# A change to a kernel

A Trainium2 kernel in raw Bass. Each change is traced through the code before it is run; then its result is given, and at the end why.

## The inputs

From the reference program:

~~~python
kernel_name = 'mk_decoder_postln_d2_seqx_r8_8e0897'
~~~

The reference program's inputs, by name, type and shape:

~~~text
x: float32 [4, 256, 256]
ctx_512: float32 [4, 512, 64]
L0_attn_Wq: float32 [256, 256]
L0_attn_Wk: float32 [256, 256]
L0_attn_Wv: float32 [256, 256]
L0_attn_Wo: float32 [256, 256]
L0_xattn_Wq: float32 [2048, 256]
L0_xattn_w_kc_q: float32 [16, 128, 192]
L0_xattn_w_kc_kv: float32 [16, 128, 64]
L0_xattn_W_qr: float32 [16, 192, 64]
L0_xattn_W_kr: float32 [16, 64, 64]
L0_xattn_Wo: float32 [256, 2048]
L0_ffn_gate_w: float32 [8, 256]
L0_ffn_w13: float32 [8, 512, 256]
L0_ffn_w2: float32 [8, 256, 256]
L0_ffn_sw1: float32 [256, 256]
L0_ffn_sw2: float32 [256, 256]
L0_ffn_sw3: float32 [256, 256]
L0_ffn_expert_bias: float32 [8]
L1_attn_w_qkv: float32 [768, 256]
L1_attn_q_norm_w: float32 [256]
L1_attn_k_norm_w: float32 [256]
L1_attn_w_o: float32 [256, 256]
L1_xattn_Wq: float32 [2048, 256]
L1_xattn_w_kc_q: float32 [16, 128, 192]
L1_xattn_w_kc_kv: float32 [16, 128, 64]
L1_xattn_W_qr: float32 [16, 192, 64]
L1_xattn_W_kr: float32 [16, 64, 64]
L1_xattn_Wo: float32 [256, 2048]
L1_ffn_gate_w: float32 [32, 256]
L1_ffn_Wg: float32 [32, 256, 96]
L1_ffn_Wu: float32 [32, 256, 96]
L1_ffn_Wd: float32 [32, 96, 256]
L1_ffn_cWg: float32 [16, 256, 128]
L1_ffn_cWu: float32 [16, 256, 128]
L1_ffn_cWd: float32 [16, 128, 256]
~~~

## The kernel

This version passes the check below. Parts that the changes do not touch are left out, as marked.

~~~python
from contextlib import ExitStack
import numpy as np
import concourse.bass as bass
from concourse import mybir
F32 = mybir.dt.float32
F32R = mybir.dt.float32r
BF16 = mybir.dt.bfloat16
I32 = mybir.dt.int32
U32 = mybir.dt.uint32
ALU = mybir.AluOpType
ACT = mybir.ActivationFunctionType
AX = mybir.AxisListType
P = 128
B, S, D = 4, 256, 256
NT = B * S // P
DC = D // P
# ... lines 17 to 23 left out
NH1, HD1, WIN = 16, 16, 128
E1, I1, C1, IC1 = 32, 96, 16, 128
HB = (E1 * I1 + C1 * IC1) // 512
LN_EPS, RMS_EPS = 1e-5, 1e-6
STAGES = 6
DEV = []
def program(nc, a, out):
    ctx = ExitStack()
    with ctx:
        rounded_buffers = {}
        def rat(kb, n):
            if (kb, n) not in rounded_buffers:
                with nc.sbuf_tensor(f"below_rounded{len(rounded_buffers)}", [P, int(kb * 256)], F32), \
                        nc.sbuf_tensor(f"rounded_at_{int(kb * 1024)}_{n}", [P, n], F32R) as t:
                    rounded_buffers[kb, n] = t[:, :]
            return rounded_buffers[kb, n]
        with nc.sbuf_tensor("mem", [P, 204 * 256], F32) as mem:
            pass
        ps = [ctx.enter_context(nc.psum_tensor(f"ps{i}", [P, 512], F32)) for i in range(8)]
        def sem(name):
            return ctx.enter_context(nc.semaphore(name))
        def at(kb, n, dt=F32, pattern=None, **k):
            words = n if dt != BF16 else n // 2
            v = mem[:, int(kb * 256):int(kb * 256) + words]
            v = v if dt == F32 else v.bitcast(dt)
            return v.rearrange(pattern, **k) if pattern else v
        X = at(0, NT * D, pattern="p (t d) -> p t d", t=NT)
        XT = at(8, DC * B * S, pattern="p (c s) -> p c s", c=DC)
        ident = at(16, P)
        identb = at(16.5, P, BF16)
        small = at(17, 7 * 256)
        KV = at(24, B * KC * 2 * DK, pattern="p (n c d) -> p n c d", c=2, d=DK)
        KH, KL = ([rat(kb + 2 * b, L) for b in range(B)] for kb in (32, 192))
        QS = [rat(40 + 2 * h, B * S // 2) for h in range(H)]
        PW = at(72, NPAIR * D, pattern="p (g n) -> p g n", g=NPAIR)
        PR = [at(kb, L) for kb in (80, 82, 84, 86, 200, 202)]
        SB = [0, 1, 2, 7]
        CT = [at(kb, NPAIR * B * S, pattern="p (g s) -> p g s", g=NPAIR) for kb in (144, 136)]
        PT = [at(88 + 8 * i, 4 * 2 * S, pattern="p (k h s) -> p k h s", k=KC, h=2) for i in range(2)]
        AR = 104
        cols = [0]
        def col(n):
            cols[0] += n
            return small[:, cols[0] - n:cols[0]]
        stats, aggr = col(6), col(2 * NT).rearrange("p (t c) -> p t c", c=2)
        vareps, rstd, mhalf = col(NT), col(NT), col(1)
        nmax, esum, rinv = col(8), col(8), col(8)
        ld = {}
        def load(eng, name, dst, src):
            ld[name] = sem("ld_" + name) if name not in ld else ld[name]
            eng.dma_start(dst, src).then_inc(ld[name], 16)
        def declare(*names):
            for n in names:
                ld[n] = sem("ld_" + n)
        declare("x", "xT", "a0qk", "a0v", "a0o", "kv", "kvtab", "ident", "x0fold", "x0proj")
        s_identb = sem("identb_ready")
        s_const = sem("const_ready")
        o_ready, y_added, var_ready, rstd_ready = sem("out_ready"), sem("y_added"), sem("var_ready"), sem("rstd_ready")
        xn_ready, xTp_ready, xT_ready = sem("xn_ready"), sem("xTp_ready"), sem("xT_ready")
        dve_step, act_step, pool_step = sem("dve_step"), sem("act_step"), sem("pool_step")
# ... lines 84 to 88 left out
        a0_qk, a0_qk_ev, a0_v, a0_v_ev = sem("a0_qk"), sem("a0_qk_ev"), sem("a0_v"), sem("a0_v_ev")
        a0_s, a0_max, a0_exp, a0_nrm = sem("a0_scores"), sem("a0_max"), sem("a0_exp"), sem("a0_normed")
        a0_t, a0_t_ev, a0_av, a0_o_ev = sem("a0_probsT"), sem("a0_probsT_ev"), sem("a0_av"), sem("a0_out_ev")
        kv_rot, kvt_mm, kvt_hi, kvt_ev = sem("kv_rotated"), sem("kvT_psum"), sem("kvT_high"), sem("kvT_ready")
        fold_mm, fold_ev = sem("fold_psum"), sem("fold_ready")
        x_q, x_qhi, x_qlo, x_rope = sem("q_psum"), sem("q_high"), sem("q_low"), sem("q_rotated")
        x_s, x_max, x_exp, x_nrm = sem("scores"), sem("neg_max"), sem("probs"), sem("probs_normed")
        x_rec, x_t, x_tev_a, x_tev_d = sem("sum_recip"), sem("probsT_psum"), sem("probsT_even"), sem("probsT_odd")
        x_pv, x_ctx = sem("context_psum"), sem("context_ready")
        s_out = sem("out_stored")
        raw_ld = [sem(f"raw_loaded{i}") for i in range(3)]
        q_a, q_c, q_d = sem("q_exponents"), sem("q_rounded"), sem("q_clipped")
        declare("sw", "sw2", "gate", "route", "a1w", "a1tab", "a1n", "x1proj", "x1fold", "x1q", "x1tab")
        f_log, f_sig, f_hot = sem("f_logits"), sem("f_scores"), sem("f_onehots")
        f_wt, f_wt_ev = sem("f_wT_psum"), sem("f_wT_ready")
        f_up, f_silu, f_sh = sem("f_shared_psum"), sem("f_shared_silu"), sem("f_shared_ready")
        f_mr, f_mr_ev, f_qt, f_qt_ev = sem("f_mask_psum"), sem("f_mask_ready"), sem("f_tokT_psum"), sem("f_tokT_ready")
        f_qm, f_h, f_hs, f_hh = sem("f_masked_ready"), sem("f_hidden_psum"), sem("f_hidden_silu"), sem("f_hidden_ready")
        f_ht, f_ht_ev, f_hm = sem("f_hidT_psum"), sem("f_hidT_ready"), sem("f_hid_masked")
# ... lines 108 to 115 stand in the diff
        e_xlo, e_whi, e_wlo, e_t_hi = sem("e_tokens_low"), sem("e_weights_high"), sem("e_weights_low"), sem("e_actT_high")
        ring_ld = [sem(f"ring_loaded{i}") for i in range(4)]
        e_gu, e_silu, e_a, e_t, e_t_ev, e_dn = sem("e_up"), sem("e_silu"), sem("e_act"), sem("e_actT"), sem("e_actT_ready"), sem("e_down")
        wqk = at(AR, DC * 512, pattern="p (c n) -> p c n", c=DC)
        wv0 = at(AR + 4, DC * D, pattern="p (c n) -> p c n", c=DC)
        wo0 = at(AR + 6, DC * D, pattern="p (c n) -> p c n", c=DC)
        qk = at(40, NT * 512, pattern="p (t n) -> p t n", t=NT)
        vT = at(56, DC * B * S, pattern="p (c s) -> p c s", c=DC)
        oT0 = at(64, DC * B * S, pattern="p (c s) -> p c s", c=DC)
        A0 = [at(80 + 2 * i, DC * D, pattern="p (m f) -> p m f", m=DC) for i in range(2)]
        AT0 = [at(84 + 2 * i, DC * D, pattern="p (c e) -> p c e", c=DC) for i in range(2)]
        a0nm, a0sum, a0rec = (col(2 * B).rearrange("p (b m) -> p b m", m=2) for _ in range(3))
        SC0 = float(1.0 / np.sqrt(8))
# ... lines 129 to 152 left out
        mrow = at(40, 2 * E0 * B * S, BF16, "p (m s) -> p m s", m=2 * E0)
        q8 = at(72, 2 * NT * D, BF16, "p (s t d) -> p s t d", s=4, t=4)
        qT8 = at(94, 2 * DC * B * S, BF16, "p (s c t) -> p s c t", s=4, c=DC)
        shT = at(86, 2 * B * S, pattern="p (m s) -> p m s", m=2)
        QM = [at(160 + 16 * i, E0 * DC * 512, BF16, "p (e c s) -> p e c s", e=E0, c=DC) for i in range(2)]
        HM = [at(kb, E0 * DC * 512, BF16, "p (e c s) -> p e c s", e=E0, c=DC) for kb in (112, 160, 176, 136)]
# ... lines 159 to 162 left out
        gate0, gate1 = col(DC * E0).rearrange("p (c e) -> p c e", c=DC), col(DC * E1).rearrange("p (c e) -> p c e", c=DC)
        iota, bias0 = col(E1), col(E0)
        blkP, blkS = ([col(16) for _ in range(2)] for _ in range(2))
        blkC, blkN = ([col(8).bitcast(BF16) for _ in range(2)] for _ in range(2))
        score0, choice0 = (col(NT * E0).rearrange("p (t e) -> p t e", e=E0) for _ in range(2))
        max0 = col(NT * 8).rearrange("p (t e) -> p t e", e=8)
        idx0 = col(NT * 8).bitcast(U32).rearrange("p (t e) -> p t e", e=8)
        pick0 = col(NT * 4).rearrange("p (t k) -> p t k", k=4)
        hot0 = col(2 * NT * E0).rearrange("p (j t e) -> p j t e", j=2, t=NT)
        hot0b = col(NT * E0).bitcast(BF16).rearrange("p (j t e) -> p j t e", j=2, t=NT)
        prod0 = col(2 * NT * E0).rearrange("p (j t e) -> p j t e", j=2, t=NT)
        top0 = col(2 * NT).rearrange("p (j t) -> p j t", j=2)
        den0 = col(NT)
        wqkv = at(128, DC * 3 * D, pattern="p (c n) -> p c n", c=DC)
        wo1 = at(134, DC * D, pattern="p (c n) -> p c n", c=DC)
        nw1 = at(84, 2 * D, pattern="p (a n) -> p a n", a=2)
        rope1 = at(102, 2 * 2 * HD1, pattern="p (a q d) -> p a q d", a=2, q=2)
# ... lines 180 to 201 stand in the diff
        wo_1 = at(168, H * D, pattern="p (h n) -> p h n", h=H)
        wqr_1 = at(184, H * DQ, pattern="p (h q) -> p h q", h=H)
        wkr_1 = at(196, H * DK, pattern="p (h d) -> p h d", h=H)
        W2 = at(104, 2 * NPAIR * 3 * DK, pattern="p (v g c d) -> p v g c d", v=2, g=NPAIR, c=3)
        AQ = at(168, DC * H * DQ, pattern="p (c n) -> p c n", c=DC)
        qtab = at(128, 2 * 3 * S, pattern="p (v c s) -> p v c s", v=2, c=3)
# ... lines 208 to 213 left out
        abTh, abTl = ([rat(48 + 2 * i + 6 * v, 512) for i in range(3)] for v in range(2))
        XTh, XTl = (rat(24 + 8 * v, DC * B * S).rearrange("p (c s) -> p c s", c=DC) for v in range(2))
        WH, WL = [168, 60, 84], [180, 72, 136]
        WPIECE = 3
        def wpart(bufs, n, piece):
            size = 2 * BLOCKS[n % NB][0]
            return rat(bufs[n % 3] + 4 * piece, size)
# ... lines 221 to 228 left out
        def _(sp):
# ... lines 230 to 232 left out
            load(sp, "x", X, a["x"])
            load(sp, "ident", ident, a["ident"])
# ... lines 235 to 261 left out
            load(sp, "a1tab", mask1, a["a1_mask"])
# ... lines 263 to 271 left out
            def fin():
                for t in range(NT):
                    sp.wait_ge(xn_ready, NT * (STAGES - 1) + t + 1)
                    sp.dma_start(out[:, t, :], X[:, t, :]).then_inc(s_out, 16)
# ... lines 276 to 294 left out
            for t in range(NT):
                sp.wait_ge(xn_ready, NT * (STAGES - 1) + t + 1)
                sp.dma_start(out[:, t, :], X[:, t, :]).then_inc(s_out, 16)
            sp.wait_ge(s_out, 16 * NT)
        @block.tensor
        def _(pe):
# ... lines 301 to 320 left out
            def channel_attention():
# ... lines 322 to 370 left out
                pe.wait_ge(ld["ident"], 16)
# ... lines 372 to 456 left out
            def cross_attention(lay, first, end):
                u0, g0 = UNITS * lay, UNITS // 4 * lay
                for i in range(first, end + 8):
                    if i < end:
# ... lines 461 to 465 left out
                        g, qt, hh = i // 4, i // 2 % 2, i % 2
# ... lines 467 to 500 left out
            def experts_layer0():
# ... lines 502 to 543 left out
                def token_transposes(s):
# ... lines 545 to 550 left out
                    for t in range(4):
                        for c in range(DC):
                            mm = pe.transpose(dst[:, c, t * P:(t + 1) * P], q8[:, s, t, c * P:(c + 1) * P], identb)
                    mm.then_inc(f_qt, 1)
                def hidden_transposes(s):
# ... lines 556 to 559 left out
                    for t in range(4):
                        for c in range(2):
                            mm = pe.transpose(dst[:, c, t * P:(t + 1) * P], q8[:, s, t, c * P:(c + 1) * P], identb)
# ... lines 563 to 593 left out
            def window_attention():
                pe.wait_ge(ld["a1w"], 32)
                def transposes(t):
# ... lines 597 to 599 left out
                    for a2 in range(2):
                        for c in range(4):
                            mm = pe.transpose(ps[4 + 2 * (t % 2) + a2][:, c * P:(c + 1) * P],
                                              qp[t % 2][:, 16 * a2 + 4 * c:16 * a2 + 4 * c + 4, :].rearrange("p h d -> p (h d)"), ident)
                    mm.then_inc(a1_tp, 1)
                for t in range(NT):
                    pe.wait_ge(xT_ready, 2 * NT + t + 1)
                    if t >= 2:
                        pe.wait_ge(a1_qh, t - 1)
                        pe.wait_ge(a1_v, t - 1)
# ... lines 610 to 612 left out
                    for c in range(DC):
                        mm = pe.matmul(ps[2 * (t % 2) + 1][:, 0:D], XT[:, c, t * P:(t + 1) * P], wqkv[:, c, 512:768],
                                       start=c == 0, stop=c == DC - 1)
                    mm.then_inc(a1_qkv, 1)
                    if t >= 2:
# ... lines 618 to 633 stand in the diff
                            pe.wait_ge(a1_tev, NT)
# ... lines 635 to 689 stand in the diff
                    mm = pe.matmul(bank, aT1[:, c, t * P:(t + 1) * P], wo1[:, c, :], start=c == 0, stop=c == DC - 1)
                return mm
            def fold_layer1():
                f = [FOLDS0]
                def bank():
                    pe.wait_ge(fold_ev, f[0] - 1)
                    f[0] += 1
# ... lines 697 to 703 stand in the diff
                    for v in range(2):
                        dst, r = bank(), slice(64 * v, 64 * v + 64)
                        for p in range(2):
                            h = 2 * (2 * g + p)
                            o = 3 * DK * p
                            for rows, c, hd, q0, n in ((0, 0, h, 0, P), (0, 1, h, P, 64), (64, 1, h + 1, 0, 64), (0, 2, h + 1, 64, P)):
                                mm = pe.matmul(dst[rows:rows + n, o + c * DK:o + (c + 1) * DK], wqr_1[r, hd, q0:q0 + n],
# ... lines 711 to 759 left out
            def experts_layer1():
# ... lines 761 to 766 left out
                for w in range(UF + 2):
# ... lines 768 to 795 left out
                    if 0 <= j < UF:
# ... lines 797 to 806 left out
                        for c in range(wd // P):
                            ah, al = abTh[j % 3][:, c * P:(c + 1) * P], abTl[j % 3][:, c * P:(c + 1) * P]
                            pe.matmul(dst, ah, wh[:, c, :], start=k == 0 and c == 0 and tt % 2 == 0, stop=False,
                                      skip_group_check=True)
                            pe.matmul(dst, ah, wl[:, c, :], start=False, stop=False, skip_group_check=True)
                            mm = pe.matmul(dst, al, wh[:, c, :], start=False, stop=k == NB - 1 and c == wd // P - 1,
                                           skip_group_check=True)
# ... lines 814 to 843 left out
        def _(dve):
            def step(ins):
                link(dve, dve_step, "dve", ins)
            def output_and_layernorm(n):
                def normalise(t):
                    g = NT * n + t
                    dve.wait_ge(rstd_ready, g + 1)
                    dve.tensor_scalar(X[:, t, :], X[:, t, :], aggr[:, t, 0:1], rstd[:, t:t + 1],
                                      ALU.subtract, ALU.mult).then_inc(xn_ready, 1)
                for t in range(NT):
# ... lines 854 to 857 left out
                    dve.tensor_tensor(X[:, t, :], ps[2 + t % 2][:, 0:D], X[:, t, :], ALU.add).then_inc(y_added, 1)
# ... lines 859 to 865 left out
            def channel_attention():
# ... lines 867 to 869 left out
                def neg_max(b):
# ... lines 871 to 873 left out
                    dve.tensor_scalar(a0nm[:, b, :], a0nm[:, b, :], SC0, None, ALU.mult).then_inc(a0_max, 1)
# ... lines 875 to 886 left out
            def context_transposed(lay):
                for b in range(B):
# ... lines 889 to 892 left out
                    dve.tensor_tensor(KL[b], ps[6 + b % 2][:, :], KH[b].bitcast(F32), ALU.subtract).then_inc(kvt_ev, 1)
# ... lines 894 to 918 left out
            def cross_attention(lay, first, end):
                u0, g0 = UNITS * lay, UNITS // 4 * lay
                for i in range(first, end + 4):
# ... lines 922 to 929 left out
                    if first <= r < end:
                        dve.wait_ge(x_exp, u0 + r + 1)
                        dve.reciprocal(rinv[:, r % 8:r % 8 + 1], esum[:, r % 8:r % 8 + 1]).then_inc(x_rec, 1)
# ... lines 933 to 940 left out
                    if lay == 0:
                        k, part = i // 5, i % 5
# ... lines 943 to 974 left out
            def experts_layer0():
                dve.wait_ge(ld["route"], 32)
                dve.wait_ge(f_sig, 1)
                bias = bias0.unsqueeze(1).to_broadcast([P, NT, E0])
# ... lines 979 to 996 left out
                step(dve.tensor_scalar(den0, den0, 1e-20, None, ALU.add))
                step(dve.reciprocal(den0, den0))
                step(dve.tensor_tensor(top0, top0, den0.unsqueeze(1).to_broadcast([P, 2, NT]), ALU.mult))
                def shared(k):
                    m, h = k // 2, k % 2
                    dve.wait_ge(f_silu, k + 1)
                    dve.tensor_tensor(shT[:, m, h * 512:(h + 1) * 512], ps[2 * (k % 2) + 1][:, :], sg0[k % 2], ALU.mult)\
# ... lines 1004 to 1006 left out
                for n in range(9):
                    k = NW8 + n
                    if n < 8:
# ... lines 1010 to 1013 left out
                        for t in range(2):
                            last = dve.tensor_scalar(rawq[k % 2][:, t * D:(t + 1) * D], X[:, t0 + t, :],
                                                     top0[:, j, t0 + t:t0 + t + 1], None, ALU.mult)
# ... lines 1017 to 1022 left out
                def masked(s):
# ... lines 1024 to 1029 left out
                    for e in range(E0):
                        last = dve.tensor_tensor(QM[s % 2][:, e, :, :], qT8[:, s, :, :],
                                                 mrow[:, j * E0 + e:j * E0 + e + 1, h * 512:(h + 1) * 512].to_broadcast([P, DC, 512]),
                                                 ALU.mult)
                    last.then_inc(f_qm, 1)
                def hidden_masked(s):
# ... lines 1036 to 1038 left out
                    for e in range(E0):
                        last = dve.tensor_tensor(HM[s][:, e, :, :], qT8[:, s, :, :],
                                                 mrow[:, j * E0 + e:j * E0 + e + 1, h * 512:(h + 1) * 512].to_broadcast([P, DC, 512]),
                                                 ALU.mult)
# ... lines 1043 to 1046 left out
                for w in range(16):
# ... lines 1048 to 1051 left out
                    dve.tensor_tensor(rawq[k % 2][:, (w % 2) * D:(w % 2 + 1) * D], ps[w % 2][:, D:2 * D], sg0[w % 2][:, 0:D],
                                      ALU.mult).then_inc(f_hh, 1)
# ... lines 1054 to 1062 left out
                    if w == 13:
                        hidden_masked(0)
                for s in range(1, 4):
                    hidden_masked(s)
            def window_attention():
# ... lines 1068 to 1075 stand in the diff
                    for a2 in range(2):
                        last = dve.scalar_tensor_tensor(qh[t % 2][:, a2 * D:(a2 + 1) * D], ps[2 * (t % 2)][:, a2 * D:(a2 + 1) * D],
                                                        rs1[:, t, a2:a2 + 1], nw1[:, a2, :], ALU.mult, ALU.mult)
                    last.then_inc(a1_qh, 1)
                    dve.wait_ge(a1_qh, t + 1)
                    src = qh[t % 2].rearrange("p (h d) -> p h d", d=HD1)
                    rot = rb.rearrange("p (h d) -> p h d", d=HD1)
                    for lo, hi in ((0, hf), (hf, 0)):
                        last = dve.tensor_tensor(rot[:, :, lo:lo + hf], src[:, :, hi:hi + hf],
                                                 rope1[:, 1, t % 2:t % 2 + 1, lo:lo + hf].to_broadcast([P, 32, hf]), ALU.mult)
                    step(last)
                    dve.wait_ge(a1_ra, t + 1)
                    if t >= 2:
                        dve.wait_ge(a1_tp, t - 1)
# ... lines 1090 to 1124 stand in the diff
                    dve.wait_ge(fold_mm, f + 1)
                    dve.tensor_copy(dst, src).then_inc(fold_ev, 1)
                for g in range(NPAIR // 2):
                    copy(f, PW[:, 2 * g:2 * g + 2, :], ps[6 + f % 2][:, :].rearrange("p (a b) -> p a b", a=2))
                    f += 1
# ... lines 1130 to 1136 left out
            def rotated_queries(half):
# ... lines 1138 to 1140 left out
                for k in range(half * NPAIR, (half + 1) * NPAIR):
                    if k >= 2:
                        dve.wait_ge(x_q2, k - 1)
                    for ch in range(3):
                        q = 3 * k + ch
                        dve.wait_ge(x_q1, q + 1)
                        for v in range(2):
                            last = dve.tensor_tensor(QR[k % 2][:, ch, v, :].rearrange("p (b s) -> p b s", b=2),
                                                     ps[SB[q % 4]][:, :].rearrange("p (b s) -> p b s", b=2),
                                                     qtab[:, v, ch, :].unsqueeze(1).to_broadcast([P, 2, S]), ALU.mult)
# ... lines 1151 to 1154 left out
            def experts_layer1():
                lg = ps[6][:, 0:NT * E1].rearrange("p (t e) -> p t e", e=E1)
                dve.wait_ge(e_log, 1)
                step(dve.tensor_reduce(red1, lg, AX.X, ALU.max))
                dve.tensor_tensor(lg1, lg, red1.unsqueeze(2).to_broadcast([P, NT, E1]), ALU.subtract).then_inc(e_cent, 1)
# ... lines 1160 to 1167 left out
                for j in range(4):
                    dst = cw1 if j == 0 else eq1
                    step(dve.tensor_tensor(dst, iota.unsqueeze(1).to_broadcast([P, NT, E1]),
                                           pick1[:, :, j:j + 1].to_broadcast([P, NT, E1]), ALU.is_equal))
                    if j:
                        step(dve.tensor_tensor(cw1, cw1, eq1, ALU.add))
                dve.wait_ge(e_exp, 1)
                step(dve.tensor_reduce(den1, rw1, AX.X, ALU.add))
                step(dve.reciprocal(den1, den1))
                step(dve.tensor_tensor(rw1, rw1, den1.unsqueeze(2).to_broadcast([P, NT, E1]), ALU.mult))
                step(dve.tensor_tensor(cw1, cw1, rw1, ALU.mult))
                step(dve.tensor_reduce(den1, cw1, AX.X, ALU.add))
                step(dve.reciprocal(den1, den1))
                step(dve.tensor_tensor(cw1, cw1, den1.unsqueeze(2).to_broadcast([P, NT, E1]), ALU.mult))
                pairs = cw1.rearrange("p t (c g) -> p t c g", g=2)
                step(dve.tensor_tensor(cws1, pairs[:, :, :, 0], pairs[:, :, :, 1], ALU.add))
                step(dve.tensor_scalar(cws1, cws1, 0.05, None, ALU.mult))
                for w in range(UF):
# ... lines 1186 to 1191 left out
                    for e in range(4):
                        o = slice(e * wd // 4, (e + 1) * wd // 4)
                        last = dve.scalar_tensor_tensor(ab1[w % 2][:, o], ps[2 + w % 2][:, o], cw[:, t, e0 + e:e0 + e + 1],
                                                        sg1[w % 2][:, o], ALU.mult, ALU.mult)
# ... lines 1196 to 1207 left out
            def final_layernorm(tiles):
# ... lines 1209 to 1219 left out
                for t in tiles:
                    dve.wait_ge(rstd_ready, NT * (STAGES - 1) + t + 1)
                    dve.tensor_scalar(X[:, t, :], X[:, t, :], aggr[:, t, 0:1], rstd[:, t:t + 1],
                                      ALU.subtract, ALU.mult).then_inc(xn_ready, 1)
# ... lines 1224 to 1251 left out
        def _(act):
# ... lines 1253 to 1264 left out
            def channel_attention():
                for t in range(NT):
                    act.wait_ge(a0_qk, t + 1)
                    act.activation(qk[:, t, :], ps[t % 2][:, :], ACT.Copy).then_inc(a0_qk_ev, 1)
                def exps(b):
# ... lines 1270 to 1272 left out
                    for m in range(DC):
                        last = act.activation(A0[b % 2][:, m, :], ps[4 + b % 2][:, m * D:(m + 1) * D], ACT.Exp,
                                              bias=a0nm[:, b, m:m + 1], scale=SC0, accum_out=a0sum[:, b, m:m + 1])
# ... lines 1276 to 1278 left out
                for b in range(B):
# ... lines 1280 to 1282 left out
                    act.activation(oT0[:, :, b * S:(b + 1) * S],
                                   ps[b % 2][:, :].rearrange("p (m s) -> p m s", m=DC), ACT.Copy).then_inc(a0_o_ev, 1)
# ... lines 1285 to 1289 left out
            def cross_attention(lay, first, end):
                u0, g0 = UNITS * lay, UNITS // 4 * lay
                for i in range(first, end + 9):
# ... lines 1293 to 1298 left out
                    if i < end:
# ... lines 1300 to 1302 left out
                        act.activation(PR[i % 6], ps[SB[i % 4]][:, :], ACT.Exp, bias=nmax[:, i % 8:i % 8 + 1],
                                       accum_out=esum[:, i % 8:i % 8 + 1]).then_inc(x_exp, 1)
                    j = i - 4
                    if first <= j < end and (lay == 0 or j % 2 == 0):
# ... lines 1307 to 1310 left out
                        act.activation(PT[g % 2][:, :, j % 2, (j // 2 % 2) * P:(j // 2 % 2 + 1) * P],
                                       ps[3 + j % 2][:, :].rearrange("p (k s) -> p k s", k=KC), ACT.Copy)\
                           .then_inc(x_tev_a, 1)
                    g = i // 4 - 3
                    if i % 4 == 0 and first <= 4 * g:
                        b, p = g // NPAIR, g % NPAIR
                        act.wait_ge(x_pv, g0 + g + 1)
                        act.activation(CT[lay][:, p, b * S:(b + 1) * S], ps[5 + g % 2][:, 0:S], ACT.Copy).then_inc(x_ctx, 1)
            def experts_layer0():
                act.wait_ge(f_log, 1)
                act.activation(score0.rearrange("p t e -> p (t e)"), ps[0][:, 0:NT * E0], ACT.Sigmoid).then_inc(f_sig, 1)
                for f in range(NW8 // 2):
                    act.wait_ge(f_wt, f + 1)
                    dst = w13T[:, :, f * 512:(f + 1) * 512] if f < 8 else w2T[:, :, (f - 8) * 512:(f - 7) * 512]
                    act.activation(dst, ps[4 + f % 2][:, :].bitcast(BF16).rearrange("p (c n) -> p c n", c=DC), ACT.Copy)\
# ... lines 1326 to 1331 left out
                for f in range(4 * E0):
                    act.wait_ge(f_mr, f + 1)
                    act.activation(mrow[:, f // 2, (f % 2) * 512:(f % 2 + 1) * 512], ps[4 + f % 2][:, :], ACT.Copy)\
                       .then_inc(f_mr_ev, 1)
                def turned(s, done, bank, ev):
                    act.wait_ge(done, s + 1)
                    act.activation(qT8[:, s, :, :], ps[bank + s % 2][:, :].bitcast(BF16).rearrange("p (c t) -> p c t", c=DC),
                                   ACT.Copy).then_inc(ev, 1)
# ... lines 1340 to 1353 left out
                    turned(s, f_ht, 6, f_ht_ev)
            def window_attention():
                for t in range(NT):
                    act.wait_ge(a1_qkv, t + 1)
                    for a2 in range(2):
# ... lines 1359 to 1365 stand in the diff
                            act.wait_ge(a1_tp, j + 1)
                            for a2, dst in enumerate((qT1, kT1)):
                                last = act.activation(dst[:, :, j * P:(j + 1) * P],
# ... lines 1369 to 1404 stand in the diff
                    high_queries(16 + k, 4 + k % 2)
            def weights_high(n, part):
                size = 2 * BLOCKS[n % NB][0]
                if part == 0:
                    act.wait_ge(ring_ld[n % 4], 16 * (n // 4 + 1))
# ... lines 1410 to 1413 left out
                act.activation(wpart(WH, n, part), at(RING[n % 4], 3 * size)[:, part * size:(part + 1) * size], ACT.Copy).then_inc(e_whi, 1)
            def experts_layer1():
# ... lines 1416 to 1418 left out
                act.activation(rw1.rearrange("p t e -> p (t e)"), lg1.rearrange("p t e -> p (t e)"), ACT.Exp).then_inc(e_exp, 1)
                for w in range(UF + 1):
# ... lines 1421 to 1427 left out
                    if j >= 0:
# ... lines 1429 to 1432 left out
                        act.activation(abTh[j % 3][:, 0:wd], ps[4 + j % 2][:, 0:wd], ACT.Copy).then_inc(e_t_hi, 1)
# ... lines 1434 to 1451 left out
            for half in range(2):
                narrow_queries(half)
                if half == 1:
                    for part in range(WPIECE):
                        weights_high(0, part)
# ... lines 1457 to 1462 left out
        def _(pool):
            def step(ins):
                link(pool, pool_step, "pool", ins)
# ... lines 1466 to 1473 left out
            def rstd_of(g, t):
                pool.wait_ge(var_ready, g + 1)
                step(pool.tensor_scalar(vareps[:, t:t + 1], aggr[:, t, 1:2], 1.0, LN_EPS, ALU.mult, ALU.add))
                pool.tensor_tensor(rstd[:, t:t + 1], vareps[:, t:t + 1], mhalf, ALU.pow).then_inc(rstd_ready, 1)
            def tokens_low(t):
                cols = slice(t * P, (t + 1) * P)
                pool.wait_ge(xT_ready, 4 * NT + t + 1)
                pool.tensor_tensor(XTl[:, :, cols], XT[:, :, cols], XTh[:, :, cols].bitcast(F32), ALU.subtract).then_inc(e_xlo, 1)
            def weights_low(n, part):
                size = 2 * BLOCKS[n % NB][0]
                pool.wait_ge(e_whi, WPIECE * n + part + 1)
                pool.tensor_tensor(wpart(WL, n, part), at(RING[n % 4], 3 * size)[:, part * size:(part + 1) * size],
                                   wpart(WH, n, part).bitcast(F32), ALU.subtract).then_inc(e_wlo, 1)
            def rotate_context():
# ... lines 1488 to 1491 left out
                def table(i, d0, d1):
                    return kvtab[:, i:i + 1, :, d0:d1].to_broadcast([P, B, KC, d1 - d0])
                hf = DK // 2
                pool.tensor_tensor(by_batch(KV[:, :, 0, :], 0, DK), by_batch(kvraw, 0, DK), table(0, 0, DK), ALU.mult)
                pool.tensor_tensor(by_batch(kvtmp, 0, hf), by_batch(kvraw, hf, DK), table(1, 0, hf), ALU.mult)
                step(pool.tensor_tensor(by_batch(kvtmp, hf, DK), by_batch(kvraw, 0, hf), table(1, hf, DK), ALU.mult))
                pool.tensor_tensor(KV[:, :, 1, :], KV[:, :, 0, :], kvtmp, ALU.add).then_inc(kv_rot, 1)
                pool.wait_ge(kv_rot, 1)
                pool.tensor_copy(KV[:, :, 0, :], KV[:, :, 1, :]).then_inc(kv_rot, 1)
            def cross_attention(lay):
                u0 = UNITS * lay
                for i in range(UNITS):
                    pool.wait_ge(x_rec, u0 + i + 1)
                    pool.tensor_scalar(PR[i % 6], PR[i % 6], rinv[:, i % 8:i % 8 + 1], 1.0, ALU.mult, ALU.mult)\
# ... lines 1506 to 1508 left out
                    k, part = i // 5, i % 5
                    if lay == 0 and k < NW8 and part >= 2:
                        rounded(k, rawq[k % 3], rnd_w, part - 2)
            def rounded(k, src, rnd, part=None):
                ex = expo[k % 2]
                if part in (None, 0):
                    pool.wait_ge(q_a, k + 1)
                    step(pool.tensor_scalar(ex, ex, 1.5 * 2.0 ** 20, 1.0, ALU.mult, ALU.mult))
                if part in (None, 1):
                    step(pool.tensor_tensor(rnd[0], ex, src, ALU.add))
                if part in (None, 2):
                    if k >= 2:
                        pool.wait_ge(q_d, k - 1)
                    pool.tensor_tensor(rnd[1][k % 2], rnd[0], ex, ALU.subtract).then_inc(q_c, 1)
# ... lines 1523 to 1527 left out
            def window_attention():
                pool.wait_ge(o_ready, 3 * NT)
                step(pool.memset(qp[0], 0.0))
                pool.memset(qp[1], 0.0).then_inc(a1_pad, 1)
# ... lines 1532 to 1538 stand in the diff
                        pool.wait_ge(a1_qp, t - 1)
# ... lines 1540 to 1551 stand in the diff
            pool.tensor_copy(identb, ident).then_inc(s_identb, 1)
            rotate_context()
            output_and_layernorm(0)
            if STAGES == 1:
                return
# ... lines 1557 to 1572 left out
            for n in range(1, 2 * NB):
                for part in range(WPIECE):
                    weights_low(n, part)
                    if n == NB + 1 and part == 0:
# ... lines 1577 to 1580 left out
def layouts(i):
    f = np.float32
    def rows(w, n=P):
# ... lines 1584 to 1595 left out
    x = np.asarray(i["x"]).reshape(B * S, D)
    o["x"] = rows(x)
    o["xT"] = rows(x.T)
    o["a0_wqk"] = rows(np.concatenate([np.asarray(i["L0_attn_Wq"]), np.asarray(i["L0_attn_Wk"])], 1))
    o["a0_wv"] = rows(i["L0_attn_Wv"])
    o["a0_wo"] = rows(i["L0_attn_Wo"])
    o["ident"] = np.eye(P, dtype=f)
    o["kv"] = rows(np.asarray(i["ctx_512"]).reshape(B * L, DK))
# ... lines 1604 to 1617 left out
    o["f0_gate"], o["f1_gate"] = rows(T(i["L0_ffn_gate_w"])), rows(T(i["L1_ffn_gate_w"]))
    o["iota"] = over(np.arange(E1, dtype=f))
    o["f0_bias"] = over(i["L0_ffn_expert_bias"])
    o["f0_sw1"], o["f0_sw3"], o["f0_sw2"] = (rows(T(i[f"L0_ffn_sw{k}"])) for k in (1, 3, 2))
# ... lines 1622 to 1644 left out
    def blocks(g, u, d):
        e, _, n = np.asarray(g).shape
# ... lines 1647 to 1665 left out
~~~

## The check

Each version is built for the chip and then run in the instruction-level simulator with its race detector on. The run must end, and the outputs must be finite and agree with the reference within bounds. A version can fail by a data race, a semaphore race, a deadlock, NaN or inf, wrong values, a read of memory that it has not written, or a refusal by the build. The simulator fills memory that was never written with NaN and refuses most reads of bytes that still belong to an earlier tile.

## Change 1, to the kernel above

~~~diff
--- before.py
+++ after.py
@@ -108,8 +108,8 @@
         a1_qkv, a1_sq, a1_v, a1_rs = sem("a1_qkv"), sem("a1_squares"), sem("a1_values"), sem("a1_rms")
         a1_qh, a1_ra, a1_qp, a1_tp, a1_tev = sem("a1_scaled"), sem("a1_cos"), sem("a1_rotated"), sem("a1_qkT"), sem("a1_qkT_ready")
         a1_pad, a1_s, a1_mx, a1_ex = sem("a1_padding"), sem("a1_scores"), sem("a1_neg_max"), sem("a1_probs")
-        a1_sm, a1_rc, a1_nm, a1_t = sem("a1_masked"), sem("a1_recip"), sem("a1_normed"), sem("a1_probsT")
-        a1_te_d, a1_te_a, a1_pv = sem("a1_probsT_first"), sem("a1_probsT_second"), sem("a1_pv")
+        a1_vh, a1_mb, a1_rc, a1_t = sem("a1_values_high"), sem("a1_mask_ready"), sem("a1_recip"), sem("a1_probsT")
+        a1_th, a1_tl, a1_pv = sem("a1_probsT_high"), sem("a1_probsT_low"), sem("a1_pv")
         a1_ao, a1_at, a1_at_ev = sem("a1_out_ready"), sem("a1_outT"), sem("a1_outT_ready")
         x_q1, x_q2 = sem("q_wide_psum"), sem("q_narrow_psum")
         e_log, e_sig, e_cent, e_exp, e_cw = sem("e_logits"), sem("e_scores"), sem("e_centred"), sem("e_exps"), sem("e_weights")
@@ -180,22 +180,23 @@
         mask1 = at(200, 3 * P)
         qT1 = at(40, 4 * B * S, pattern="p (c s) -> p c s", c=4)
         kT1 = at(56, 4 * B * S, pattern="p (c s) -> p c s", c=4)
-        V1 = at(72, NT * D, pattern="p (t n) -> p t n", t=NT)
+        V1 = [rat(104 + 2 * t, 2 * D).rearrange("p (h v d) -> p h v d", h=NH1, v=2) for t in range(NT)]
         junk = at(80, 512)
         qh = [at(86 + 2 * i, 512) for i in range(2)]
         ra = [at(90 + 2 * i, 512) for i in range(2)]
         rb = at(82, 512)
         qp = [at(94 + 4 * i, 32 * 32, pattern="p (h d) -> p h d", d=32) for i in range(2)]
-        sm1 = [at(104 + 2 * i, 512) for i in range(3)]
-        pr1 = [at(110 + 2 * i, 512) for i in range(3)]
-        pt1 = [at(116 + 2 * i, 512, pattern="p (c s) -> p c s", c=4) for i in range(3)]
-        ao1 = [at(122 + 2 * i, 512) for i in range(2)]
+        pr1 = [at(72 + 2 * i, 512) for i in range(4)]
+        PTh, PTl = ([rat(kb + 2 * i, 512) for i in range(3)] for kb in (120, 80))
+        ao1 = [at(86 + i, D, pattern="p (h d) -> p h d", d=HD1) for i in range(2)]
         aT1 = at(94, DC * B * S, pattern="p (c s) -> p c s", c=DC)
         ss1, sse1, rs1 = (col(2 * NT).rearrange("p (t a) -> p t a", a=2) for _ in range(3))
         mhalf2 = col(2)
-        mx1, es1, rc1 = ([col(4) for _ in range(3)] for _ in range(3))
-        SC1 = float(1.0 / np.sqrt(HD1))
+        mx1 = [col(4) for _ in range(4)]
+        es1, rc1 = [col(NH1) for _ in range(4)], [col(NH1) for _ in range(2)]
+        maskb = at(126, 3 * P, BF16)
         U1 = 12 * B
+        SEG_END = [12 * (m // 2) + (11 if m % 2 else 3) for m in range(2 * B)]
         wq_1 = at(136, H * D, pattern="p (h d) -> p h d", h=H)
         kcq_1 = at(152, H * DQ, pattern="p (h q) -> p h q", h=H)
         kckv_1 = at(164, H * DK, pattern="p (h d) -> p h d", h=H)
@@ -618,16 +619,16 @@
                         transposes(t - 2)
                 transposes(NT - 2)
                 transposes(NT - 1)
-                def batch_out(b):
-                    pe.wait_ge(a1_ao, b + 1)
-                    if b >= 1:
-                        pe.wait_ge(a1_at_ev, b)
-                    for qt in range(2):
-                        for c in range(DC):
-                            mm = pe.transpose(ps[7][:, (2 * c + qt) * P:(2 * c + qt + 1) * P],
-                                              ao1[b % 2][:, qt * D + c * P:qt * D + (c + 1) * P], ident)
+                def outputs_turned(m):
+                    pe.wait_ge(a1_ao, m + 1)
+                    if m >= 2 and m % 2 == 0:
+                        pe.wait_ge(a1_at_ev, m // 2)
+                    for c in range(DC):
+                        o = (2 * c + m % 2) * P
+                        mm = pe.transpose(ps[7][:, o:o + P], ao1[m % 2].rearrange("p h d -> p (h d)")[:, c * P:(c + 1) * P], ident)
                     mm.then_inc(a1_at, 1)
-                for n in range(U1 + 6):
+                pe.wait_ge(a1_mb, 1)
+                for n in range(U1 + 9):
                     if n < U1:
                         b, kind, i = n // 12, n // 4 % 3, n % 4
                         if n == 0:
@@ -635,55 +636,48 @@
                             pe.wait_ge(a1_qh, NT)
                             pe.wait_ge(a1_v, NT)
                         if n >= 3:
-                            pe.wait_ge(a1_sm, n - 2)
+                            pe.wait_ge(a1_ex, n - 2)
                         rows = slice(32 * i, 32 * i + HD1)
+                        g, m = (4, maskb[:, 0:P]) if kind == 0 else (2, maskb[:, P:3 * P])
+                        pe.matmul(ps[n % 3][:, :], identb, m.unsqueeze(1).to_broadcast([P, g, 512 // g]), start=True, stop=False,
+                                  skip_group_check=True)
                         if kind == 0:
                             for c in range(4):
                                 mm = pe.matmul(ps[n % 3][:, c * P:(c + 1) * P], qT1[rows, c, b * S:b * S + P],
-                                               kT1[rows, c, b * S:b * S + P], start=True, stop=True)
+                                               kT1[rows, c, b * S:b * S + P], start=False, stop=True, skip_group_check=True)
                         else:
                             for c in range(2):
                                 cc = 2 * (kind - 1) + c
                                 mm = pe.matmul(ps[n % 3][:, c * S:(c + 1) * S], qT1[rows, cc, b * S + P:(b + 1) * S],
-                                               kT1[rows, cc, b * S:(b + 1) * S], start=True, stop=True)
+                                               kT1[rows, cc, b * S:(b + 1) * S], start=False, stop=True, skip_group_check=True)
                         mm.then_inc(a1_s, 1)
                     j = n - 3
                     if 0 <= j < U1:
-                        pe.wait_ge(a1_nm, j + 1)
+                        pe.wait_ge(a1_ex, j + 1)
                         if j >= 2:
-                            b, kind, i = (j - 2) // 12, (j - 2) // 4 % 3, (j - 2) % 4
-                            if kind == 0:
-                                pe.wait_ge(a1_te_d, 4 * b + i + 1)
-                            else:
-                                pe.wait_ge(a1_te_a, 8 * b + 4 * (kind - 1) + i + 1)
+                            pe.wait_ge(a1_tl, j - 1)
                         for c in range(4):
-                            mm = pe.transpose(ps[3 + j % 2][:, c * P:(c + 1) * P], pr1[j % 3][:, c * P:(c + 1) * P], ident)
+                            mm = pe.transpose(ps[3 + j % 2][:, c * P:(c + 1) * P], pr1[j % 4][:, c * P:(c + 1) * P], ident)
                         mm.then_inc(a1_t, 1)
                     v = n - 5
                     if 0 <= v < U1:
                         b, kind, i = v // 12, v // 4 % 3, v % 4
-                        if kind == 0:
-                            pe.wait_ge(a1_te_d, 4 * b + i + 1)
-                        else:
-                            pe.wait_ge(a1_te_a, 8 * b + 4 * (kind - 1) + i + 1)
-                        if v % 12 == 0 and b >= 2:
-                            pe.wait_ge(a1_ao, b - 1)
-                        dst = ps[5 + b % 2]
-                        if kind == 0:
-                            for c in range(4):
-                                h = 4 * c + i
-                                mm = pe.matmul(dst[:, h * HD1:(h + 1) * HD1], pt1[v % 3][:, c, :],
-                                               V1[:, 2 * b, h * HD1:(h + 1) * HD1], start=True, stop=True)
-                        else:
-                            for c in range(2):
-                                h = 4 * (2 * (kind - 1) + c) + i
-                                for kc in range(2):
-                                    mm = pe.matmul(dst[:, D + h * HD1:D + (h + 1) * HD1], pt1[v % 3][:, 2 * c + kc, :],
-                                                   V1[:, 2 * b + kc, h * HD1:(h + 1) * HD1], start=kc == 0, stop=kc == 1)
+                        m = 2 * b + (kind > 0)
+                        pe.wait_ge(a1_tl, v + 1)
+                        if v % 12 in (0, 4) and b >= 1:
+                            pe.wait_ge(a1_ao, m - 1)
+                        dst = ps[5 + m % 2][:, :].rearrange("p (h x) -> p h x", h=NH1)
+                        for c in range(4 if kind == 0 else 2):
+                            h = 4 * c + i if kind == 0 else 4 * (2 * (kind - 1) + c) + i
+                            chunks = [(c, 0)] if kind == 0 else [(2 * c, 0), (2 * c + 1, 1)]
+                            for cc, kt in chunks:
+                                for part in (PTh, PTl):
+                                    mm = pe.matmul(dst[:, h, :], part[v % 3][:, cc * P:(cc + 1) * P],
+                                                   V1[2 * b + kt][:, h, :, :].rearrange("p v d -> p (v d)"),
+                                                   start=part is PTh and kt == 0, stop=part is PTl and (cc, kt) == chunks[-1])
                         mm.then_inc(a1_pv, 1)
-                    if n >= 18 and (n - 18) % 12 == 0:
-                        batch_out((n - 18) // 12)
-                batch_out(B - 1)
+                    if n - 8 in SEG_END:
+                        outputs_turned(SEG_END.index(n - 8))
             def window_attention_out(t, bank):
                 pe.wait_ge(a1_at_ev, t // 2 + 1)
                 for c in range(DC):
@@ -697,7 +691,7 @@
                     return ps[6 + (f[0] - 1) % 2]
                 pe.wait_ge(ld["x1proj"], 32)
                 pe.wait_ge(a1_at_ev, B)
-                pe.wait_ge(a1_ao, B)
+                pe.wait_ge(a1_ao, 2 * B)
                 fold_outputs(bank, kckv_1, wo_1)
                 pe.wait_ge(ld["x1fold"], 32)
                 for g in range(NPAIR // 2):
@@ -1068,8 +1062,11 @@
                 dve.wait_ge(ld["a1n"], 16)
                 dve.wait_ge(ld["a1tab"], 32)
                 dve.wait_ge(a1_pad, 1)
+                dve.tensor_copy(maskb, mask1).then_inc(a1_mb, 1)
                 hf = HD1 // 2
                 for t in range(NT):
+                    dve.wait_ge(a1_vh, t + 1)
+                    low_values(t)
                     dve.wait_ge(a1_rs, t + 1)
                     if t >= 2:
                         dve.wait_ge(a1_ra, t - 1)
@@ -1090,35 +1087,32 @@
                     dve.tensor_tensor(qp[t % 2][:, :, 0:HD1], ra[t % 2].rearrange("p (h d) -> p h d", d=HD1), rot, ALU.add)\
                        .then_inc(a1_qp, 1)
                     dve.wait_ge(a1_qp, t + 1)
-                for n in range(U1 + 4):
+                for n in range(U1 + 7):
                     if n < U1:
-                        kind = n // 4 % 3
+                        g = 4 if n // 4 % 3 == 0 else 2
                         dve.wait_ge(a1_s, n + 1)
-                        if n >= 3:
-                            dve.wait_ge(a1_ex, n - 2)
-                        if kind == 0:
-                            g, w, m = 4, P, mask1[:, 0:P]
-                        else:
-                            g, w, m = 2, S, mask1[:, P:3 * P]
-                        sm = sm1[n % 3].rearrange("p (g w) -> p g w", g=g)
-                        dve.tensor_tensor(sm, ps[n % 3][:, :].rearrange("p (g w) -> p g w", g=g),
-                                          m.unsqueeze(1).to_broadcast([P, g, w]), ALU.add).then_inc(a1_sm, 1)
-                        dve.wait_ge(a1_sm, n + 1)
-                        step(dve.tensor_reduce(mx1[n % 3][:, 0:g], sm, AX.X, ALU.max, negate=True))
-                        dve.tensor_scalar(mx1[n % 3][:, 0:g], mx1[n % 3][:, 0:g], SC1, None, ALU.mult).then_inc(a1_mx, 1)
-                    r = n - 1
-                    if 0 <= r < U1:
-                        g = 4 if r // 4 % 3 == 0 else 2
-                        dve.wait_ge(a1_ex, r + 1)
-                        if r >= 3:
-                            dve.wait_ge(a1_nm, r - 2)
-                        dve.reciprocal(rc1[r % 3][:, 0:g], es1[r % 3][:, 0:g]).then_inc(a1_rc, 1)
+                        if n == 0:
+                            dve.wait_ge(a1_tp, NT)
+                        dve.tensor_reduce(mx1[n % 4][:, 0:g], ps[n % 3][:, :].rearrange("p (g w) -> p g w", g=g),
+                                          AX.X, ALU.max, negate=True).then_inc(a1_mx, 1)
                     j = n - 3
-                    if 0 <= j < U1 and j // 4 % 3 == 0:
-                        dve.wait_ge(a1_t, j + 1)
-                        if j >= 3:
-                            dve.wait_ge(a1_pv, j - 2)
-                        dve.tensor_copy(pt1[j % 3].rearrange("p c s -> p (c s)"), ps[3 + j % 2][:, :]).then_inc(a1_te_d, 1)
+                    if 0 <= j < U1:
+                        dve.wait_ge(a1_th, j + 1)
+                        dve.tensor_tensor(PTl[j % 3], ps[3 + j % 2][:, :], PTh[j % 3].bitcast(F32), ALU.subtract).then_inc(a1_tl, 1)
+                    if n - 6 in SEG_END:
+                        m = SEG_END.index(n - 6)
+                        dve.wait_ge(a1_pv, SEG_END[m] + 1)
+                        dve.reciprocal(rc1[m % 2], es1[m % 4]).then_inc(a1_rc, 1)
+                        if m >= 2:
+                            dve.wait_ge(a1_at, m - 1)
+                        sums = ps[5 + m % 2][:, :].rearrange("p (h v d) -> p h v d", h=NH1, v=2)
+                        step(dve.tensor_copy(ao1[m % 2], sums[:, :, 0, :]))
+                        step(dve.tensor_tensor(ao1[m % 2], ao1[m % 2], sums[:, :, 1, :], ALU.add))
+                        dve.tensor_tensor(ao1[m % 2], ao1[m % 2], rc1[m % 2].unsqueeze(2).to_broadcast([P, NH1, HD1]), ALU.mult)\
+                           .then_inc(a1_ao, 1)
+            def low_values(t):
+                dve.tensor_tensor(V1[t][:, :, 1, :], ps[2 * (t % 2) + 1][:, 0:D].rearrange("p (h d) -> p h d", d=HD1),
+                                  V1[t][:, :, 0, :].bitcast(F32), ALU.subtract).then_inc(a1_v, 1)
             def fold_layer1():
                 f = FOLDS0
                 def copy(f, dst, src):
@@ -1359,7 +1353,8 @@
                         last = act.activation(junk[:, a2 * D:(a2 + 1) * D], ps[2 * (t % 2)][:, a2 * D:(a2 + 1) * D], ACT.Square,
                                               accum_out=ss1[:, t, a2:a2 + 1])
                     last.then_inc(a1_sq, 1)
-                    act.activation(V1[:, t, :], ps[2 * (t % 2) + 1][:, 0:D], ACT.Copy).then_inc(a1_v, 1)
+                    act.activation(V1[t][:, :, 0, :], ps[2 * (t % 2) + 1][:, 0:D].rearrange("p (h d) -> p h d", d=HD1), ACT.Copy)\
+                       .then_inc(a1_vh, 1)
                     act.wait_ge(a1_sq, t + 1)
                     for j in ([t - 2] if t < NT - 1 else [t - 2, t - 1, t]):
                         if j >= 0:
@@ -1369,36 +1364,33 @@
                                                       ps[4 + 2 * (j % 2) + a2][:, :].rearrange("p (c s) -> p c s", c=4), ACT.Copy)
                             last.then_inc(a1_tev, 1)
                 def batch_outT(b):
-                    act.wait_ge(a1_at, b + 1)
+                    act.wait_ge(a1_at, 2 * b + 2)
                     act.activation(aT1[:, :, b * S:(b + 1) * S], ps[7][:, :].rearrange("p (c s) -> p c s", c=DC), ACT.Copy)\
                        .then_inc(a1_at_ev, 1)
-                for n in range(U1 + 6):
+                for n in range(U1 + 9):
                     if n < U1:
-                        g = 4 if n // 4 % 3 == 0 else 2
+                        b, kind, i = n // 12, n // 4 % 3, n % 4
+                        m = 2 * b + (kind > 0)
                         act.wait_ge(a1_mx, n + 1)
-                        if n >= 3:
-                            act.wait_ge(a1_t, n - 2)
-                            act.wait_ge(a1_rc, n - 2)
+                        if n >= 4:
+                            act.wait_ge(a1_t, n - 3)
+                        if n % 12 in (0, 4) and m >= 4:
+                            act.wait_ge(a1_rc, m - 3)
+                        g = 4 if kind == 0 else 2
                         w = 512 // g
                         for c in range(g):
-                            last = act.activation(pr1[n % 3][:, c * w:(c + 1) * w], sm1[n % 3][:, c * w:(c + 1) * w], ACT.Exp,
-                                                  bias=mx1[n % 3][:, c:c + 1], scale=SC1, accum_out=es1[n % 3][:, c:c + 1])
+                            h = 4 * c + i if kind == 0 else 4 * (2 * (kind - 1) + c) + i
+                            last = act.activation(pr1[n % 4][:, c * w:(c + 1) * w], ps[n % 3][:, c * w:(c + 1) * w], ACT.Exp,
+                                                  bias=mx1[n % 4][:, c:c + 1], accum_out=es1[m % 4][:, h:h + 1])
                         last.then_inc(a1_ex, 1)
                     j = n - 3
-                    if 0 <= j < U1 and j // 4 % 3 != 0:
+                    if 0 <= j < U1:
                         act.wait_ge(a1_t, j + 1)
                         if j >= 3:
                             act.wait_ge(a1_pv, j - 2)
-                        act.activation(pt1[j % 3].rearrange("p c s -> p (c s)"), ps[3 + j % 2][:, :], ACT.Copy).then_inc(a1_te_a, 1)
-                    if n >= 17 and (n - 17) % 12 == 0:
-                        b = (n - 17) // 12
-                        act.wait_ge(a1_pv, 12 * (b + 1))
-                        if b >= 2:
-                            act.wait_ge(a1_at, b - 1)
-                        act.activation(ao1[b % 2], ps[5 + b % 2][:, :], ACT.Copy).then_inc(a1_ao, 1)
-                    if n >= 19 and (n - 19) % 12 == 0:
-                        batch_outT((n - 19) // 12)
-                batch_outT(B - 1)
+                        act.activation(PTh[j % 3], ps[3 + j % 2][:, :], ACT.Copy).then_inc(a1_th, 1)
+                    if n >= 20 and (n - 20) % 12 == 0:
+                        batch_outT((n - 20) // 12)
             def narrow_queries(half):
                 for k in range(half * NPAIR, (half + 1) * NPAIR):
                     act.wait_ge(x_q2, k + 1)
@@ -1532,7 +1524,8 @@
                 pool.wait_ge(ld["a1tab"], 32)
                 for t in range(NT):
                     pool.wait_ge(a1_sq, t + 1)
-                    step(pool.tensor_scalar(sse1[:, t, :], ss1[:, t, :], 1.0 / D, RMS_EPS, ALU.mult, ALU.add))
+                    pool.tensor_scalar(sse1[:, t, 0:1], ss1[:, t, 0:1], HD1 / D, RMS_EPS * HD1, ALU.mult, ALU.add)
+                    step(pool.tensor_scalar(sse1[:, t, 1:2], ss1[:, t, 1:2], 1.0 / D, RMS_EPS, ALU.mult, ALU.add))
                     pool.tensor_tensor(rs1[:, t, :], sse1[:, t, :], mhalf2, ALU.pow).then_inc(a1_rs, 1)
                     pool.wait_ge(a1_qh, t + 1)
                     if t >= 2:
@@ -1540,12 +1533,6 @@
                     pool.tensor_tensor(ra[t % 2].rearrange("p (h d) -> p h d", d=HD1),
                                        qh[t % 2].rearrange("p (h d) -> p h d", d=HD1),
                                        rope1[:, 0, t % 2:t % 2 + 1, :].to_broadcast([P, 32, HD1]), ALU.mult).then_inc(a1_ra, 1)
-                for n in range(U1):
-                    g = 4 if n // 4 % 3 == 0 else 2
-                    pool.wait_ge(a1_rc, n + 1)
-                    v = pr1[n % 3].rearrange("p (g w) -> p g w", g=g)
-                    pool.tensor_tensor(v, v, rc1[n % 3][:, 0:g].unsqueeze(2).to_broadcast([P, g, 512 // g]), ALU.mult)\
-                        .then_inc(a1_nm, 1)
             pool.memset(mhalf2, -0.5)
             step(pool.memset(mhalf, -0.5))
             pool.wait_ge(ld["ident"], 16)
~~~

### Trace

**Step 1. The hunks in order.**
- Semaphores: seven names leave and seven arrive. New ones are `a1_vh`, `a1_mb`, `a1_th`, `a1_tl`.
- Layout: `V1` becomes eight rounded [P,512] buffers at 104..120 KB, `pr1` four at 72..80, `PTh` 120..126, `PTl` 80..86, `ao1` 86..88, `maskb` 126..126.75. The columns `mx1`, `es1`, `rc1` change, and `SEG_END` is added.
- PE: a mask matmul goes into `ps[n % 3]`, `pr1` has four slots, PV is split into high and low parts in `ps[5 + m % 2]`, and `outputs_turned(m)` fills `ps[7]`.
- Fold: waits for `a1_ao` at 2*B.
- DVE: mask copy, `low_values`, max straight from PSUM, `PTl`, late normalisation.
- ACT: V high part, exp from PSUM, all `PTh`, `batch_outT`.
- Pool: q scale goes into `sse1`, and the normalising loop is removed.

**Step 2. Do the new places overlap live bytes?** With E0 = 8, `HM[0]` covers 112..128, under `V1[4..7]`, `PTh` and `maskb`. PE reads `HM` in layer 0, before the qkv matmuls; the Trainium skill states that matmuls complete in program order, so ACT's `a1_qkv` wait covers the `V1` writes. `maskb` is written after `dve.wait_ge(a1_pad, 1)`, and Pool reaches that after `pool.wait_ge(o_ready, 3 * NT)`, so the output matmuls are done.

`PTl[2]` at 84..86 lies on `nw1`. Its last reader is DVE's tile-7 scaling, followed by DVE's own `a1_qh` wait. `PTl[0]` lies on `junk`, ACT's own output before `a1_sq`; `PTl[1]` lies on `rb`, last read before `a1_qp`. `ao1` lies on `qh[0]`, last read by Pool before `a1_ra`. Later, `PW` (72..80) and `W2` (104..116) are written by DVE after `fold_mm`, behind all PV on PE. What hidden DMAs place at 104..128 is not shown.

**Step 3. Small columns.** The old statistics took 36 words and the new take 16+64+32 = 112, so 76 more. Printed uses up to here come to about 1100 of 1792; some later layout lines are left out, so the print alone does not make the total certain.

**Step 4. V split, tiles 0, 2, 7.** ACT writes `V1[t][:, :, 0, :]` and raises `a1_vh`. DVE waits for t+1, subtracts from the same bank and raises `a1_v`. PE at t = 2 rewrites banks 0 and 1 after `a1_qh` 1 and `a1_v` 1, hence after both readers. At t = 7 ACT raises `a1_vh` 8 before waiting for the remaining transposes, so DVE is not starved. Every [h, v, d] element is written: 16*2*16 = 512. The DVE subtraction has one PSUM input, as the skill demands.

**Step 5. Is the scale kept?** `SC1` = 1/4 is gone from exp. Pool computes `ss*HD1/D + RMS_EPS*HD1`, whose power -0.5 is the RMS factor divided by 4, for column 0 (q) only. The mask is now unscaled, harmless for a large negative value. The first of the two `tensor_scalar` has no `step`, but the second's completion is waited on; the skill calls each Q7 core strict FIFO, and completion needs all eight, so the first is covered.

**Step 6. The mask matmul.** `identb` is [P,128] bf16 and the moving operand is bf16 with 4*128 or 2*256 columns, both 512. The output is mask row p. `start=True` clears the bank and sets all 512 columns; each score matmul with `start=False` adds over its own columns, once. Is the operand ready? `pe.wait_ge(a1_mb, 1)` stands before the loop; `identb` served the layer-0 transposes. The mask spans all rows while the score has row group i. The skill warns of different row tiles in one bank at the same time; here the full-height matmul shares the score's row strip. The skill does not state this mixed pairing, so some doubt remains. Units with different i use different banks until exp is done. A mask of -inf would give 0*inf = NaN in the identity product; its values sit in left-out lines.

**Step 7. Score ring, n = 0, 3, 47.** PE at n = 3 waits for `a1_ex` 1 before rewriting bank 0. DVE reduces bank n%3, then ACT reads it after `a1_mx` n+1, so they never share it. `mx1[n % 4]` at n = 4 replaces unit 0's value; `a1_s` 5 follows `a1_ex` 2, so it has been read. `pr1[0]` at n = 4 waits for `a1_t` 1, the transposes of unit 0.

**Step 8. Probability split.** PE writes bank 3+j%2 after `a1_tl` j-1, so DVE has finished unit j-2, and `a1_th` precedes that. ACT writes `PTh[j % 3]` after `a1_pv` j-2, and DVE's `PTl` follows through `a1_th`. Both outputs are rounded views, so the F32R matmuls get rounded operands.

**Step 9. PV accumulation.** Kind 0, one head: `PTh` starts, `PTl` stops. Kind 1: chunk 2c `PTh` starts, `PTl`, then chunk 2c+1 with tile 2b+1, `PTl` stops. Heads run one after another, so a `start` clearing the bank's bits interrupts no open group, and finished data stay. Columns h*32..h*32+31 cover all 512.

**Step 10. Segments and normalising.** `SEG_END` is 3, 11, 15, 23, 27, 35, 39, 47. DVE handles m = 0 at n = 9 after `a1_pv` 4, raised by PE at n = 8. PE at n = 17 starts m = 2 in bank 5 after `a1_ao` 1; at n = 21 m = 3 needs `a1_ao` 2, from DVE n = 17. `es1[0]` is reused by ACT at n = 24 after `a1_rc` 1. Is `rc1` visible to the multiply? Two `step` waits on later DVE instructions intervene, and the skill gives VectorE a strict FIFO. `ao1[m % 2]` is reused after `a1_at` m-1.

**Step 11. Turning the outputs, ends of loops, deadlock.** PE turns m = 0 at n = 11, m = 1 at 19, m = 2 at 23 after `a1_at_ev` 1, which ACT gives at n = 20 following `a1_at` 2. Last: DVE m = 7 at n = 53 of 0..54, PE at 55 of 0..56, ACT at 56 of 0..56. Column (2c + m%2)*128 matches the `(c s)` view. At n = 17 DVE needs only PE's scores and transposes of that trip, while PE's PV needs `a1_ao` 1 from DVE 9; no cycle.

**Step 12. Removed waits and banks afterwards.** `a1_nm`, `a1_sm`, `a1_te_d` and `a1_te_a` have no printed user left. Fold waits for `a1_at_ev` B and `a1_ao` 2*B, freeing banks 6 and 7. Banks 2 and 3 for the output are freed by `a1_ex` 48 and `a1_tl` 48.

**Step 13. Weighing.** No printed line shows a fault. The riskiest new access is the PV bank being rewritten while DVE sums it, closed by `pe.wait_ge(a1_ao, m - 1)`. Remaining risks are the unseen mask values, the column total and the mask matmul sharing a bank. A pass is forecast.

Verdict before the run: it passes the check (chance of passing: 80 in 100).

### Result

The version passed the check.

## Why change 1 passed

A near version deadlocked:

~~~text
DeadlockException: Deadlock detected!
simulate(): machine quiescent with 67 timeline(s) still parked — deadlock:
  core 0 I-11203: parked on SemWait { wait: SyncWait { sync_type: semaphore, id: 208, ant_name: Some("a1_probsT_high"), wait_mode: sem_ge_imm, wait_value: Some(14), wait_reg: None }, receive_overhead_ns: 7 }
  core 0 I-139: parked on SemWait { wait: SyncWait { sync_type: semaphore, id: 138, ant_name: Some("fold_psum"), wait_mode: sem_ge_imm, wait_value: Some(42), wait_reg: None }, receive_overhead_ns: 0 }
[cut]
~~~

From that version to this one:

~~~diff
--- before.py
+++ after.py
@@ -194,5 +194,5 @@
         mhalf2 = col(2)
         mx1 = [col(4) for _ in range(4)]
-        es1, rc1 = ([col(NH1) for _ in range(2)] for _ in range(2))
+        es1, rc1 = [col(NH1) for _ in range(4)], [col(NH1) for _ in range(2)]
         maskb = at(126, 3 * P, BF16)
         U1 = 12 * B
@@ -1103,5 +1103,5 @@
                         m = SEG_END.index(n - 6)
                         dve.wait_ge(a1_pv, SEG_END[m] + 1)
-                        dve.reciprocal(rc1[m % 2], es1[m % 2]).then_inc(a1_rc, 1)
+                        dve.reciprocal(rc1[m % 2], es1[m % 4]).then_inc(a1_rc, 1)
                         if m >= 2:
                             dve.wait_ge(a1_at, m - 1)
@@ -1375,6 +1375,6 @@
                         if n >= 4:
                             act.wait_ge(a1_t, n - 3)
-                        if n % 12 in (0, 4) and m >= 2:
-                            act.wait_ge(a1_rc, m - 1)
+                        if n % 12 in (0, 4) and m >= 4:
+                            act.wait_ge(a1_rc, m - 3)
                         g = 4 if kind == 0 else 2
                         w = 512 // g
@@ -1382,5 +1382,5 @@
                             h = 4 * c + i if kind == 0 else 4 * (2 * (kind - 1) + c) + i
                             last = act.activation(pr1[n % 4][:, c * w:(c + 1) * w], ps[n % 3][:, c * w:(c + 1) * w], ACT.Exp,
-                                                  bias=mx1[n % 4][:, c:c + 1], accum_out=es1[m % 2][:, h:h + 1])
+                                                  bias=mx1[n % 4][:, c:c + 1], accum_out=es1[m % 4][:, h:h + 1])
                         last.then_inc(a1_ex, 1)
                     j = n - 3
@@ -1392,5 +1392,4 @@
                     if n >= 20 and (n - 20) % 12 == 0:
                         batch_outT((n - 20) // 12)
-                batch_outT(B - 1)
             def narrow_queries(half):
                 for k in range(half * NPAIR, (half + 1) * NPAIR):
~~~

The easiest place to break is the reuse of `es1`. ACT waits on `a1_rc` before its first exp of a segment, and later in the same trip it supplies the next `a1_th`, which DVE may need before it reaches that reciprocal.

In the near version `es1` had two slots and ACT waited `act.wait_ge(a1_rc, m - 1)` for m >= 2. At n = 16, m = 3, so ACT waits for `a1_rc` 2 before its `PTh` copy of j = 13, the one that raises `a1_th` to 14. DVE at n = 16 waits `dve.wait_ge(a1_th, j + 1)`, which is 14. Its second reciprocal comes only at n = 17, since `SEG_END[1]` is 11. Neither moves. The message prints this DVE side, `a1_probsT_high` with `wait_value: Some(14)`; ACT's parked wait is likely in the cut part.

The passing version has four slots, `es1[m % 4]`, and `act.wait_ge(a1_rc, m - 3)` from m = 4. ACT at n = 24, 28, 36 and 40 needs `a1_rc` 1, 2, 3 and 4, which DVE gives at n = 9, 17, 21 and 29. Each is reached without ACT's blocked trip: by n = 40 ACT has raised `a1_th` 37, and DVE's trip 29 needs 27.

The rule, from the code: a queue that waits before supplying what the other queue needs first closes a cycle.

The trace in hindsight. Step 10 holds the deciding slot count: `es1[0]` reused at n = 24 after `a1_rc` 1. Step 11 says of n = 17 "DVE needs only PE's scores and transposes of that trip". False: DVE there also waits for ACT's `a1_th` 15 and for `a1_pv` 12. For n = 17 that step tested only PE against DVE, so the cycle between ACT and DVE through `a1_rc` and `a1_th` that stopped the near version was not looked for, and step 13 named another line as the riskiest. Step 1 miscounts the semaphores: four names leave and four arrive, while `a1_rc`, `a1_t` and `a1_pv` stay. Step 2 rested on E0 = 8, which is not printed. The pass settles the mask values, the column total and the bank sharing for this run of the checker; the mixed row heights in one bank on a chip are not run.

To carry over. When a ring's reuse wait is placed ahead of other work on the same queue, run each trip where it stands, not only the first, and check that the queue which must satisfy it does not first need that later work.
